# A change to a kernel

A Trainium2 kernel in raw Bass. Each change is traced through the code before it is run; then its result is given, and at the end why.

## The inputs

The reference program's inputs, by name, type and shape:

~~~text
x: float32 [32, 128, 128]
ctx_2048: float32 [32, 128, 256]
L0_attn_attn_mask: int32 [2, 256]
L0_attn_W_q: float32 [16, 128, 64]
L0_attn_W_k: float32 [16, 128, 64]
L0_attn_W_v: float32 [16, 128, 64]
L0_attn_W_o: float32 [16, 64, 128]
L0_attn_b_q: float32 [16, 64]
L0_attn_b_k: float32 [16, 64]
L0_attn_b_v: float32 [16, 64]
L0_attn_b_o: float32 [128]
L0_attn_ln_w: float32 [128]
L0_attn_ln_b: float32 [128]
L0_xattn_w_qkv: float32 [384, 128]
L0_xattn_w_proj: float32 [128, 128]
L0_xattn_b_proj: float32 [128]
L0_ffn_gate_w: float32 [8, 128]
L0_ffn_gate_proj_w: float32 [8, 256, 128]
L0_ffn_up_proj_w: float32 [8, 256, 128]
L0_ffn_down_proj_w: float32 [8, 128, 256]
~~~

## The kernel

This version passes the check below. Parts that the changes do not touch are left out, as marked.

~~~python
from contextlib import ExitStack
import concourse.bass as bass
from concourse import mybir
F32 = mybir.dt.float32
BF16 = mybir.dt.bfloat16
F16 = mybir.dt.float16
I32 = mybir.dt.int32
ALU = mybir.AluOpType
ACT = mybir.ActivationFunctionType
AX_X = mybir.AxisListType.X
P = 128
NB = 32
D = 128
H = 16
E1 = 64
PAIRS = H // 2
G1 = 4
HPG = H // G1
E2 = D // H
HALVES = 2
UNITS = 4
ROWS = 32
SHIFT = 16.0
X2_SCALE = 16.0
W2_SCALE = 16.0
QKV_SCALE = X2_SCALE * W2_SCALE
KEYS2 = 2 * P
NE = 8
HID = 256
HT = HID // P
TOPK = 2
TOKENS = NB * P
CAPACITY = int(1.25 * TOKENS / NE)
CB = 4
NC = NB // CB
LISTS = TOPK * NE
LT = CAPACITY // P
SLOTS = LISTS * CAPACITY
ROW = D + 2
NOWHERE = 1 << 20
CHUNKS = ((0, 3), (3, 2))
UNITS_OF_ROWS = LISTS * len(CHUNKS)
YB = 5
ROUTED = ((0, 6), (6, 6), (12, 6), (18, 6), (24, 4), (28, 2), (30, 1), (31, 1))
RANKS = 3 * P + NE
EPS = 1e-5
X1_SCALE = 16.0
NORM_SCALE = 256.0
W_SCALE = 256.0
H_SCALE = 16.0
Z_SCALE = 4.0
MASKED = -3.0e38
def weight_banks(e):
    return ((0, 1), (2, 3), (4, 5), (0, 1))[e] if e < 4 else (5, 5)
def routed(b, lag):
    return [(t, b0, n) for t, (b0, n) in enumerate(ROUTED) if b == b0 + n + 2 + lag]
def scattered(b, g):
    return [(t, b0 + q // 2, q % 2) for t, (b0, n) in enumerate(ROUTED)
            for q in (4 * (b - b0 - n - 5) + g,) if 0 <= q < 2 * n]
def unit_of(n):
    l, c = divmod(n, len(CHUNKS))
    first, tiles = CHUNKS[c]
    return l, c, l % NE, l // NE, first, tiles
def rows_sent(n):
    return 16 * sum(unit_of(m)[5] for m in range(n % YB, n + 1, YB))
def peel(body, b, steps):
    body(b, b % 2, lambda k: 0 <= b + k < NB, steps)
def run_batches(eng, first, last, body, steps, after={}):
    for b in range(first, 3):
        peel(body, b, steps)
        if b in after:
            after[b]()
    for b in range(3, last):
        peel(body, b, steps)
def run_joined(self_attention, cross_attention):
    for b, ahead in ((NB - 2, -2), (NB - 1, -1)):
        for g in range(G1):
            peel(self_attention, b, (g,))
            peel(cross_attention, ahead, (g,))
    peel(self_attention, NB, range(G1))
def unit_heads(u):
    return [(t, l) for t in (2 * (u // 2), 2 * (u // 2) + 1) for l in (2 * (u % 2), 2 * (u % 2) + 1)]
def back(b, parity, g, k, n):
    off, unit = divmod(g - k, n)
    return off, unit, (parity + off) % 2
def build(nc, x, ctx, W_q, W_k, W_v, W_o, b_q, b_k, b_v, b_o, ln_w, ln_b, w_qkv, w_proj, b_proj,
          gate_w, gate_proj_w, up_proj_w, down_proj_w, out):
    es = ExitStack()
    with es:
        def sb(name, shape, dt=F32):
            return es.enter_context(nc.sbuf_tensor(name, shape, dt))
        def sem(name):
            return es.enter_context(nc.semaphore(name))
        es.enter_context(nc.allow_non_contiguous_dma(reason="small weights and biases, loaded once"))
        x_all = sb("x_all", [P, NB, D])
# ... lines 96 to 133 left out
        running = sb("running", [P, 2, LISTS])
        limit = sb("limit", [P, LISTS])
        blank = sb("blank", [P, ROW], I32)
        rev_i = sb("rev_i", [P, NE], I32)
        rev = sb("rev", [P, NE])
        raw_s = sb("raw_s", [P, 5, P])
        raw_gu = sb("raw_gu", [P, 2 * NE * HT, P])
# ... lines 141 to 198 left out
        slot_ids = sb("slot_ids", [P, LISTS, LT], I32)
        slot_weights = sb("slot_weights", [P, LISTS, LT])
        idle = sb("idle", [P, 1])
        rows_in = w1[:, :, :, :, :].rearrange("p a i h e -> p (a i h e)").bitcast(F32)[:, 0:3 * LT * ROW].rearrange(
            "p (a j w) -> p a j w", a=3, w=ROW)
# ... lines 204 to 207 left out
        h_hi, h_lo = hidden[:, 0, :, :, :], hidden[:, 1, :, :, :]
        y_sb = wo_all[:, :, :, :].rearrange("p a t q -> p (a t q)")[:, 0:YB * 3 * D].rearrange(
            "p (a j d) -> p a j d", a=YB, j=3)
        y_in = raw_gu
        bv_wide = probsT[:, 0:2, :].rearrange("p a q -> p (a q)")
        z_aug = zT[:, 0:4, :].rearrange("p t q -> p (t q)")
        raw_d = kT[:, :, :, :].rearrange("p a t q -> p (a t) q")
        ps = [es.enter_context(nc.psum_tensor(f"ps{i}", [P, 512], F32)) for i in range(8)]
        slots = nc.dram_tensor("slots", (SLOTS, ROW), F32).ap()
        y_part = [nc.dram_tensor(f"y_part{k}", (TOKENS, D), F32).ap() for k in range(TOPK)]
        alone = sem("alone")
        const_filled = sem("const_filled"); const_ready = sem("const_ready"); masks_ready = sem("masks_ready")
        x_first_loaded = sem("x_first_loaded"); x_rest_loaded = sem("x_rest_loaded")
# ... lines 221 to 230 left out
        raw_experts_loaded = sem("raw_experts_loaded"); raw_s_transposed = sem("raw_s_transposed")
        raw_s_taken = sem("raw_s_taken"); weights_high = sem("weights_high")
        weights_transposed = sem("weights_transposed"); weights_split = sem("weights_split")
        blank_ready = sem("blank_ready"); slots_blank = sem("slots_blank"); y_zeroed = sem("y_zeroed")
        sa_stats = sem("sa_stats"); sa_mean_var = sem("sa_mean_var"); sa_var_eps = sem("sa_var_eps")
        sa_rstd = sem("sa_rstd")
        sa_bias_added = sem("sa_bias_added"); sa_norm = sem("sa_norm")
# ... lines 238 to 274 left out
        hidden_ready = sem("hidden_ready"); hidden_high = sem("hidden_high"); hidden_split = sem("hidden_split")
        expert_output = sem("expert_output"); y_ready = sem("y_ready")
        y_sent = [sem(f"y_sent{i}") for i in range(YB)]
        y_loaded = [sem(f"y_loaded{i}") for i in range(NC)]; y_added = sem("y_added")
        stored = sem("stored")
        block = es.enter_context(nc.Block())
        out_r = out.rearrange("b t d -> t b d")
        def bcast(ap, n):
            return ap.unsqueeze(2).to_broadcast([ap.shape[0], ap.shape[1], n])
        @block.sync
        def _(sp):
            xr = x.rearrange("b t d -> t b d")
            sp.dma_start(x_all[:, 0:4, :], xr[:, 0:4, :]).then_inc(x_first_loaded, 16)
            for dst, src, loaded in ((wq, W_q, qkv_loaded[0]), (wk, W_k, qkv_loaded[1]), (wv, W_v, qkv_loaded[2])):
                sp.dma_start(dst[:, :, :], src.rearrange("h d e -> d h e")).then_inc(loaded, 16)
            for a in range(2):
                wo_r = W_o.rearrange("(t a) e d -> a e t d", a=2)
                sp.dma_start(wo[64 * a:64 * a + 64, :, :], wo_r[a]).then_inc(wo_loaded, 16)
            sp.dma_start(raw_s[:, 0:3, :], w_qkv.rearrange("(c p) d -> p c d", p=P)).then_inc(raw_s_loaded, 16)
            sp.dma_start(raw_s[:, 3, :], w_proj).then_inc(raw_s_loaded, 16)
            sp.dma_start(raw_s[0:NE, 4, :], gate_w).then_inc(raw_s_loaded, 16)
            sp.dma_start(x_all[:, 4:NB, :], xr[:, 4:NB, :]).then_inc(x_rest_loaded, 16)
            sp.wait_ge(blank_ready, 3)
            sp.dma_start(slots.rearrange("(p j) w -> p j w", p=P),
                         blank[:, :].bitcast(F32).unsqueeze(1).to_broadcast([P, SLOTS // P, ROW])).then_inc(slots_blank, 16)
            for k in range(TOPK):
                sp.dma_start(y_part[k].rearrange("(p j) d -> p j d", p=P),
                             blank[:, 0:D].bitcast(F32).unsqueeze(1).to_broadcast([P, NB, D])).then_inc(y_zeroed, 16)
            def context(b, parity, valid, steps):
                if valid(1):
                    n, np_ = b + 1, (parity + 1) % 2
                    if valid(0):
                        sp.wait_ge(context_loaded, 16 * n)
                    if valid(-1):
                        sp.wait_ge(ca_context_keys, n - 1)
                        sp.wait_ge(ca_context_values, n - 1)
                    sp.dma_start(ctx_row[:, np_, :], ctx[n, :, :]).then_inc(context_loaded, 16)
            run_batches(sp, -1, NB - 1, context, None)
            sp.wait_ge(sa_z_in_bank, HALVES * NB)
            tiles = NE * HT
            sp.dma_start(raw_gu[:, 0:tiles, :],
                         gate_proj_w.rearrange("e (c p) d -> p (e c) d", p=P)).then_inc(raw_experts_loaded, 16)
            sp.dma_start(raw_gu[:, tiles:2 * tiles, :],
                         up_proj_w.rearrange("e (c p) d -> p (e c) d", p=P)).then_inc(raw_experts_loaded, 16)
            sp.dma_start(raw_d.rearrange("p (e c) h -> p e (c h)", c=HT),
                         down_proj_w.rearrange("e d h -> d e h")).then_inc(raw_experts_loaded, 16)
            def wait_sent(last):
                for n in range(max(0, last - YB + 1), last + 1):
                    sp.wait_ge(y_sent[n % YB], rows_sent(n))
            def load_output(k):
                yr = y_part[k].rearrange("(b p) d -> p b d", p=P)
                for c in range(NC):
                    if k > 0:
                        sp.wait_ge(y_added, c + 1)
                    sp.dma_start(y_in[:, CB * c:CB * c + CB, :], yr[:, CB * c:CB * c + CB, :]).then_inc(y_loaded[c], 16)
            sp.wait_ge(rows_scattered, 16 * NB * TOPK)
            for l in range(LISTS):
                if l >= 3:
                    sp.wait_ge(xg_in_bank, 2 * (l - 3) + 2)
                    sp.wait_ge(meta_taken, 2 * (l - 3) + 2)
                if l == NE + 5:
                    wait_sent(2 * NE - 1)
                    load_output(0)
                own = slots[l * CAPACITY:(l + 1) * CAPACITY, :].rearrange("(p j) w -> p j w", p=P)
                sp.dma_start(rows_in[:, l % 3, :, :], own).then_inc(rows_loaded[l % 3], 16)
            wait_sent(UNITS_OF_ROWS - 1)
            load_output(1)
            for c in range(NC):
                sp.wait_ge(y_added, NC + c + 1)
                sp.dma_start(out_r[:, CB * c:CB * c + CB, :], x_all[:, CB * c:CB * c + CB, :]).then_inc(stored, 16)
            sp.wait_ge(stored, 16 * NC)
        @block.gpsimd
        def _(pool):
# ... lines 348 to 354 left out
            nc.gpsimd.affine_select(out=ident[:, :], in_=ident[:, :], compare_op=ALU.not_equal, fill=1.0,
                                    base=0, pattern=[[-1, P]], channel_multiplier=1).then_inc(const_ready, 1)
            nc.gpsimd.affine_select(out=causal[:, :, :], in_=causal[:, :, :], compare_op=ALU.is_ge,
                                    fill=MASKED, base=0, pattern=[[0, HPG], [-1, P]],
                                    channel_multiplier=1).then_inc(const_ready, 1)
            nc.gpsimd.affine_select(out=hmask[:, :, :], in_=hmask[:, :, :], compare_op=ALU.is_ge, fill=0.0, base=0,
                                    pattern=[[-32, 4], [-E2, 4]], channel_multiplier=1).then_inc(const_ready, 1)
            nc.gpsimd.iota(rev_i[:, :], pattern=[[-1, NE]], base=NE, channel_multiplier=0).then_inc(const_ready, 1)
            nc.gpsimd.affine_select(out=upto[:, :], in_=upto[:, :], compare_op=ALU.is_ge, fill=0.0, base=0,
                                    pattern=[[1, P]], channel_multiplier=-1).then_inc(const_ready, 1)
            pool.wait_ge(const_ready, 5)
            nc.gpsimd.tensor_copy(rev[:, :], rev_i[:, :]).then_inc(const_ready, 1)
            nc.gpsimd.affine_select(out=hmask[:, :, :], in_=hmask[:, :, :], compare_op=ALU.is_ge, fill=0.0, base=E2 - 1,
                                    pattern=[[32, 4], [E2, 4]], channel_multiplier=-1).then_inc(const_ready, 1)
            nc.gpsimd.tensor_copy(ident_b[:, :], ident[:, :]).then_inc(const_ready, 1)
            nc.gpsimd.tensor_copy(ident_h[:, :], ident[:, :]).then_inc(const_ready, 1)
            def self_attention(b, parity, valid, steps):
                for g in steps:
# ... lines 373 to 387 left out
                    if valid(2):
                        n = b + 2
                        if g == 0:
                            pool.wait_ge(sa_mean_var, n + 1)
                            pool.sem_inc(alone)
                            nc.gpsimd.tensor_scalar(ve[:, 0:1], mv[:, 0, 1:2], 1.0 + EPS, EPS ** 2,
                                                    ALU.mult, ALU.add).then_inc(sa_var_eps, 1)
                            pool.wait_ge(sa_var_eps, n + 1)
                            nc.gpsimd.tensor_tensor(rstd[:, 0:1], ve[:, 0:1], neg_half[:, :],
                                                    ALU.pow).then_inc(sa_rstd, 1)
                    if valid(0) and g == 3:
                        if not valid(-1):
                            pool.wait_ge(bo_ready, 1)
                        pool.wait_ge(sa_norm, b + 1)
                        nc.gpsimd.tensor_tensor(x_all[:, b, :], x_all[:, b, :], bo[:, :], ALU.add).then_inc(sa_bias_added, 1)
            def cross_attention(b, parity, valid, steps):
                for g in steps:
# ... lines 405 to 413 left out
                    if g == 1 and valid(-3):
# ... lines 415 to 417 left out
                        nc.gpsimd.tensor_scalar(ve[:, 3:4], mv[:, 3, 1:2], EPS, NORM_SCALE ** -2,
                                                ALU.add, ALU.mult).then_inc(ff_var_eps, 1)
                        pool.wait_ge(ff_var_eps, n + 1)
                        nc.gpsimd.tensor_tensor(rstd[:, 3:4], ve[:, 3:4], neg_half[:, :], ALU.pow).then_inc(ff_rstd, 1)
# ... lines 422 to 427 left out
                    if g == 2 and valid(2):
                        n = b + 2
                        pool.wait_ge(ca_mean_var, n + 1)
                        pool.sem_inc(alone)
                        nc.gpsimd.tensor_scalar(ve[:, 2:3], mv[:, 2, 1:2], EPS, None, ALU.add).then_inc(ca_var_eps, 1)
                        pool.wait_ge(ca_var_eps, n + 1)
                        nc.gpsimd.tensor_tensor(rstd[:, 2:3], ve[:, 2:3], neg_half[:, :], ALU.pow).then_inc(ca_rstd, 1)
# ... lines 435 to 459 left out
                    if g == 3 and valid(2):
                        n = b + 2
                        pool.wait_ge(ca_norm, n + 1)
                        nc.gpsimd.tensor_tensor(x_all[:, n, :], x_all[:, n, :], bp[:, :], ALU.add).then_inc(ca_bias_added, 1)
                    for t, m, k in scattered(b, g):
                        pool.wait_ge(slots_ready, t + 1)
                        pool.wait_ge(row_weights_ready, t + 1)
                        pool.wait_ge(ff_x_split, m + 1)
                        pool.wait_ge(slots_blank, 16)
                        nc.gpsimd.indirect_dma_start(slots, bass.IndirectOffsetOnAxis(ap=slot[:, m, k:k + 1], axis=0),
                                                     rows[:, m, k:k + ROW], None, bounds_check=SLOTS - 1,
                                                     oob_is_err=False).then_inc(rows_scattered, 16)
            def prepare():
                nc.gpsimd.memset(va[:, :, :, :, :], 0.0).then_inc(values_zeroed, 1)
                nc.gpsimd.memset(keys4[:, :, :, :], SHIFT)
                nc.gpsimd.memset(padded[:, :, :, :], 0.0)
                nc.gpsimd.memset(blank[:, 0:D], 0).then_inc(blank_ready, 1)
                nc.gpsimd.memset(blank[:, D:ROW], NOWHERE).then_inc(blank_ready, 1)
                nc.gpsimd.iota(row_ids, pattern=[[P, NB]], base=0, channel_multiplier=1).then_inc(blank_ready, 1)
                nc.gpsimd.iota(base_i[:, :], pattern=[[CAPACITY, LISTS]], base=-1, channel_multiplier=0).then_inc(blank_ready, 1)
                pool.wait_ge(blank_ready, 4)
                nc.gpsimd.tensor_copy(running[:, 0, :], base_i[:, :]).then_inc(blank_ready, 1)
                pool.wait_ge(blank_ready, 5)
                nc.gpsimd.tensor_scalar(limit[:, :], running[:, 0, :], float(CAPACITY), None, ALU.add).then_inc(blank_ready, 1)
                pool.wait_ge(values_zeroed, 1)
                nc.gpsimd.memset(va[:, :, :, :, E2:E2 + 1], 1.0).then_inc(values_zeroed, 1)
                pool.wait_ge(values_zeroed, 2)
                pool.wait_ge(row_biases_loaded, 32)
            run_batches(pool, -2, NB - 2, self_attention, range(G1), {-2: prepare})
            run_joined(self_attention, cross_attention)
            run_batches(pool, 0, NB + 6, cross_attention, range(UNITS))
            pool.wait_ge(y_zeroed, 16 * TOPK)
            def keep_meta(l):
                k = l // NE
                pool.wait_ge(rows_loaded[l % 3], 16 * (l // 3 + 1))
                nc.gpsimd.tensor_copy(slot_ids[:, l, :], rows_in[:, l % 3, :, ROW - 1 - k].bitcast(I32)).then_inc(meta_taken, 1)
                nc.gpsimd.tensor_copy(slot_weights[:, l, :], rows_in[:, l % 3, :, k * (ROW - 1)]).then_inc(meta_taken, 1)
            for l in range(3):
                keep_meta(l)
            for n in range(UNITS_OF_ROWS):
                l, c, e, k, first, tiles = unit_of(n)
                pool.wait_ge(meta_taken, 2 * l + 2)
                pool.wait_ge(y_ready, n + 1)
                for j in range(tiles):
                    nc.gpsimd.indirect_dma_start(y_part[k], bass.IndirectOffsetOnAxis(ap=slot_ids[:, l, first + j:first + j + 1], axis=0),
                                                 y_sb[:, n % YB, j, :], None, bounds_check=TOKENS - 1,
                                                 oob_is_err=False).then_inc(y_sent[n % YB], 16)
                if c == 0 and l + 3 < LISTS:
                    keep_meta(l + 3)
        @block.scalar
        def _(act):
            act.dma_start(raw_ln[0:1, :], ln_w.rearrange("(o n) -> o n", o=1)).then_inc(ln_loaded, 16)
            act.dma_start(raw_ln[1:2, :], ln_b.rearrange("(o n) -> o n", o=1)).then_inc(ln_loaded, 16)
            for i, src in enumerate((b_q, b_k, b_v)):
                act.dma_start(raw_b[:, i, :], src.rearrange("(t a) e -> t (a e)", a=2)).then_inc(biases_loaded, 16)
            act.dma_start(bo[:, :], b_o.rearrange("(o n) -> o n", o=1).to_broadcast([P, D])).then_inc(row_biases_loaded, 16)
            act.dma_start(bp[:, :], b_proj.rearrange("(o n) -> o n", o=1).to_broadcast([P, D])).then_inc(row_biases_loaded, 16)
            for i, w in enumerate((wq, wk, wv)):
                act.wait_ge(qkv_loaded[i], 16)
# ... lines 519 to 522 left out
                def copy_transposed(g):
                    off, u, _ = back(b, parity, g, 2, G1)
                    if valid(off):
                        act.wait_ge(sa_pT_in_bank, G1 * (b + off) + u + 1)
                        nc.scalar.copy(probsT[:, u, :], ps[6][:, :]).then_inc(sa_pT_taken, 1)
                def exponentials(u):
                    if valid(0):
                        act.wait_ge(sa_max, G1 * b + u + 1)
                        for i in range(HPG):
                            last = nc.scalar.activation(probs[:, u, i * P:(i + 1) * P],
                                                        ps[u][:, i * P:(i + 1) * P], ACT.Exp,
                                                        bias=nmax[:, u, i:i + 1])
                        last.then_inc(sa_exp, 1)
# ... lines 536 to 612 left out
            def take_weights(e, part):
                bank = ps[weight_banks(e)[part]]
                tiles = (slice(0, 2 * HT), slice(2 * HT, 3 * HT))[part]
                act.wait_ge(weights_transposed, 2 * e + part + 1)
                nc.scalar.activation(w_hi[:, e, tiles, :], bank[:, 0:(tiles.stop - tiles.start) * P], ACT.Copy,
                                     scale=W_SCALE).then_inc(weights_high, 1)
# ... lines 619 to 628 left out
            def take_rows(l):
                act.wait_ge(xg_in_bank, 2 * l + 1)
                first, tiles = CHUNKS[0]
                nc.scalar.copy(xg[:, l % 2, :, 0:tiles * P], ps[4][:, 0:tiles * P].bitcast(F16).rearrange(
                    "p (a q) -> p a q", a=2)).then_inc(xg_taken, 1)
# ... lines 634 to 652 left out
        def _(dve):
            dve.wait_ge(ln_transposed, 1)
            nc.vector.tensor_scalar(lnwb[:, :], ps[1][:, 0:2], X1_SCALE, None, ALU.mult).then_inc(ln_ready, 1)
            dve.wait_ge(ln_ready, 1)
            def self_attention(b, parity, valid, steps):
                def maximum(u):
                    if valid(0):
                        dve.wait_ge(sa_scores, HALVES * b + u // 2 + 1)
                        nc.vector.reduce_max(nmax[:, u, :], ps[u][:, :].rearrange("p (h k) -> p h k", h=HPG),
                                             AX_X, negate=True).then_inc(sa_max, 1)
                def sums(off, u):
                    if valid(off):
                        t = G1 * (b + off) + u
                        dve.wait_ge(sa_exp, t + 1)
                        nc.vector.reduce_sum(rsum[:, u, :], probs[:, u, :].rearrange("p (h k) -> p h k", h=HPG),
                                             AX_X).then_inc(sa_sums, 1)
                        dve.wait_ge(sa_sums, t + 1)
                        nc.vector.reciprocal(rinv[:, u, :], rsum[:, u, :]).then_inc(sa_inverse_sums, 1)
                for g in steps:
                    if g == 3 and valid(2):
# ... lines 673 to 675 left out
                        nc.vector.tensor_scalar(xT[:, :], ps[7][:, 0:P], lnwb[:, 0:1], lnwb[:, 1:2],
                                                ALU.mult, ALU.add).then_inc(sa_xT_taken, 1)
                    if g == 0:
                        maximum(0)
# ... lines 680 to 731 left out
            def prepare():
                dve.wait_ge(biases_transposed, 1)
                nc.vector.tensor_scalar(bq[:, :], ps[1][:, 0:PAIRS], E1 ** -0.5, None, ALU.mult)
                nc.vector.tensor_copy(bk[:, :], ps[1][:, PAIRS:2 * PAIRS])
                nc.vector.tensor_copy(bv[:, :], ps[1][:, 2 * PAIRS:3 * PAIRS]).then_inc(biases_ready, 1)
                dve.wait_ge(biases_ready, 1)
                for i, w in enumerate((wq, wk, wv)):
                    dve.wait_ge(w1_high_ready, i + 1)
                    nc.vector.scalar_tensor_tensor(out=w1_lo[:, i, :, :], in0=w[:, :, :], scalar=W_SCALE,
                                                   in1=w1_hi[:, i, :, :], op0=ALU.mult,
                                                   op1=ALU.subtract).then_inc(w1_low_ready, 1)
            def prepare_cross():
# ... lines 744 to 776 left out
                nc.vector.tensor_scalar(low_k[:, :], jmask[:, 1:2], -1.0 / QKV_SCALE, None, ALU.mult)
                nc.vector.tensor_scalar(k_bias[:, :], jmask[:, 3:4], SHIFT, None, ALU.mult).then_inc(masks_ready, 1)
                dve.wait_ge(masks_ready, 2)
                dve.wait_ge(values_zeroed, 2)
            def pack(dst, part, bank):
                return nc.vector.scalar_tensor_tensor(out=dst, in0=bank, scalar=1.0 / QKV_SCALE, in1=part,
                                                      op0=ALU.mult, op1=ALU.add)
            r_count = [0]
            def then(ins):
                r_count[0] += 1
                ins.then_inc(routing_step, 1)
                dve.wait_ge(routing_step, r_count[0])
            def shift(t, b0, n):
                own = slice(b0, b0 + n)
                then(nc.vector.reduce_max(rt_a[:, 0:n], logits[:, own, :], AX_X))
                nc.vector.tensor_tensor(gates[:, 0:n, :], logits[:, own, :], bcast(rt_a[:, 0:n], NE),
                                        ALU.subtract).then_inc(logits_shifted, 1)
# ... lines 794 to 811 left out
            def weigh(t, b0, n):
                own, a, r = slice(b0, b0 + n), pair_sum[:, 0:n], pair_inv[:, 0:n]
                then(nc.vector.tensor_tensor(a, topw[:, own, 0], topw[:, own, 1], ALU.add))
                then(nc.vector.scalar_tensor_tensor(out=a, in0=total[:, own], scalar=1e-9, in1=a, op0=ALU.mult, op1=ALU.add))
                dve.wait_ge(chosen_ready, t + 1)
                then(nc.vector.reciprocal(r, a))
                for k, column in enumerate((0, ROW)):
                    last = nc.vector.scalar_tensor_tensor(out=rows[:, own, column], in0=topw[:, own, k],
                                                          scalar=1.0 / (H_SCALE * W_SCALE), in1=r, op0=ALU.mult, op1=ALU.mult)
                last.then_inc(row_weights_ready, 1)
            def place(t, b0, n):
# ... lines 823 to 827 left out
                else:
                    dve.wait_ge(blank_ready, 6)
                bank = ps[7][:, RANKS:RANKS + (n + 1) * LISTS].rearrange("p (b c) -> p b c", c=LISTS)
                then(nc.vector.tensor_tensor(rk, bank[:, 0:n, :], now.unsqueeze(1).to_broadcast([P, n, LISTS]), ALU.add))
                nc.vector.tensor_tensor(after, bank[:, n, :], now, ALU.add).then_inc(ranks_taken, 1)
                then(nc.vector.tensor_tensor(ov, rk, limit[:, :].unsqueeze(1).to_broadcast([P, n, LISTS]), ALU.is_gt))
                then(nc.vector.scalar_tensor_tensor(out=ov, in0=ov, scalar=float(NOWHERE), in1=rk, op0=ALU.mult, op1=ALU.add))
# ... lines 835 to 837 left out
            def cross_attention(b, parity, valid, steps):
                near = 6 if valid(0) else 4
                for g in steps:
# ... lines 841 to 881 left out
                    if g == 0 and valid(-3):
# ... lines 883 to 885 left out
                        nc.vector.tensor_tensor(x_all[:, n, :], ps[7][:, P:2 * P], x_all[:, n, :],
                                                ALU.add).then_inc(ca_residual, 1)
                        dve.wait_ge(ca_residual, n + 1)
                        dve.sem_inc(alone)
                        nc.vector.bn_stats(bst[:, 3, :], x_all[:, n, :]).then_inc(ff_stats, 1)
                        dve.wait_ge(ff_stats, n + 1)
                        dve.sem_inc(alone)
                        nc.vector.bn_aggr(mv[:, 3, :], bst[:, 3, :]).then_inc(ff_mean_var, 1)
                    if g == 0 and valid(2):
                        n = b + 2
                        dve.sem_inc(alone)
                        nc.vector.bn_stats(bst[:, 2, :], x_all[:, n, :]).then_inc(ca_stats, 1)
                        dve.wait_ge(ca_stats, n + 1)
                        dve.sem_inc(alone)
# ... lines 900 to 931 left out
            def split_weights(e, part):
                bank = ps[weight_banks(e)[part]]
                tiles = (slice(0, 2 * HT), slice(2 * HT, 3 * HT))[part]
                dve.wait_ge(weights_high, 2 * e + part + 1)
                nc.vector.scalar_tensor_tensor(out=w_lo[:, e, tiles, :],
                                               in0=bank[:, 0:(tiles.stop - tiles.start) * P].rearrange("p (c q) -> p c q", q=P),
                                               scalar=W_SCALE, in1=w_hi[:, e, tiles, :], op0=ALU.mult,
                                               op1=ALU.subtract).then_inc(weights_split, 1)
            def take_rows(l):
                dve.wait_ge(xg_in_bank, 2 * l + 2)
                first, tiles = CHUNKS[1]
                nc.vector.tensor_copy(xg[:, l % 2, :, first * P:CAPACITY], ps[4][:, 0:tiles * P].bitcast(F16).rearrange(
                    "p (a q) -> p a q", a=2)).then_inc(xg_taken, 1)
            def weigh_output(n):
                l, c, e, k, first, tiles = unit_of(n)
                dve.wait_ge(expert_output, n + 1)
                if n >= YB:
                    dve.wait_ge(y_sent[n % YB], rows_sent(n - YB))
                dve.wait_ge(meta_taken, 2 * l + 2)
                weight = slot_weights[:, l, first:first + tiles]
                nc.vector.tensor_tensor(y_sb[:, n % YB, 0:tiles, :],
                                        ps[6 + c][:, 0:tiles * D].rearrange("p (j d) -> p j d", d=D),
                                        bcast(weight, D), ALU.mult).then_inc(y_ready, 1)
            def add_output(k, c):
                own = slice(CB * c, CB * c + CB)
                dve.wait_ge(y_loaded[c], 16 * (k + 1))
                nc.vector.tensor_tensor(x_all[:, own, :], x_all[:, own, :], y_in[:, own, :], ALU.add).then_inc(y_added, 1)
            for e in range(4):
                split_weights(e, 0)
                split_weights(e, 1)
            take_rows(0)
            for n in range(UNITS_OF_ROWS):
                l, c, e, k, first, tiles = unit_of(n)
                width = tiles * P
                for i in range(HT):
# ... lines 967 to 978 left out
                dve.wait_ge(hidden_high, n + 1)
                nc.vector.tensor_tensor(h_lo[:, n % 4, :, 0:width], hT[:, n % 2, :, 0:width], h_hi[:, n % 4, :, 0:width],
                                        ALU.subtract).then_inc(hidden_split, 1)
                if 0 <= n - 2 * NE - 7 < NC:
                    add_output(0, n - 2 * NE - 7)
            weigh_output(UNITS_OF_ROWS - 2)
            weigh_output(UNITS_OF_ROWS - 1)
            for c in range(NC):
                if c > 0:
                    dve.wait_ge(y_added, NC + c)
                else:
                    dve.wait_ge(y_added, NC)
                add_output(1, c)
        @block.tensor
        def _(pe):
            def mm(o, l, r, start=True, stop=True, **kw):
                return nc.tensor.matmul(o, l, r, start=start, stop=stop, **kw)
            def self_attention(b, parity, valid, steps):
                for g in steps:
# ... lines 998 to 1045 left out
                    if g == 3 and valid(-1):
# ... lines 1047 to 1052 left out
                        if not valid(1):
                            pe.wait_ge(ca_xT_taken, 1 if valid(0) else 2)
                        for i in range(PAIRS):
                            for k, (z, w) in enumerate(((zT_hi, wo_hi), (zT_hi, wo_lo), (zT_lo, wo_hi))):
# ... lines 1057 to 1084 left out
            def prepare():
                pe.wait_ge(biases_loaded, 48)
                pe.wait_ge(ln_ready, 1)
                for i in range(3):
                    last = nc.tensor.transpose(ps[1][:, PAIRS * i:PAIRS * (i + 1)], raw_b[:, i, :],
                                               ident[0:PAIRS, 0:PAIRS])
                last.then_inc(biases_transposed, 1)
            def prepare_cross():
                pe.wait_ge(raw_s_loaded, 16 * 3)
                for i in range(4):
                    last = nc.tensor.transpose(ps[3][:, i * P:(i + 1) * P], raw_s[:, i, :], ident[:, :])
                last.then_inc(raw_s_transposed, 1)
                nc.tensor.transpose(ps[6][:, P:P + NE], raw_s[0:NE, 4, :], ident[0:NE, 0:NE]).then_inc(raw_s_transposed, 1)
                pe.wait_ge(bv_wide_ready, 1)
                pe.wait_ge(wo_loaded, 32)
                for i in range(PAIRS):
                    last = mm(ps[6][:, 0:P], bv_wide[:, i * P:(i + 1) * P], wo[:, i, :], i == 0, i == PAIRS - 1)
                last.then_inc(bv_wo_summed, 1)
# ... lines 1103 to 1133 left out
            def scores(b, g):
                if g == 0:
                    pe.wait_ge(ca_keys_taken, b + 1)
                    pe.wait_ge(ca_k_packed, b + 1)
                    pe.wait_ge(ca_q_packed, b + 1)
                if g > 0 or b > 0:
                    pe.wait_ge(ca_max, UNITS * b + g)
                for i, (t, l) in enumerate(unit_heads(g)):
                    r = slice(ROWS * l, ROWS * l + ROWS)
                    last = mm(ps[i % 2][:, (i // 2) * KEYS2:(i // 2 + 1) * KEYS2], q_part[r, b % 2, t, :],
                              kT2[r, b % 3, t, :])
                last.then_inc(ca_scores, 1)
# ... lines 1146 to 1159 left out
            def transpose_weights(e, part):
                bank = ps[weight_banks(e)[part]]
                if e >= 3:
                    pe.wait_ge(weights_split, 2 if e == 3 else 2 * e + part)
                if part == 0:
                    for i in range(HT):
# ... lines 1166 to 1172 left out
            def cross_attention(b, parity, valid, steps):
                n = b + 1
                near = 6 if valid(0) else 4
                for g in steps:
# ... lines 1177 to 1232 left out
                    if g == 2 and valid(-3):
                        pe.wait_ge(ff_norm, b - 2)
                        pe.wait_ge(ca_residual, b - 2)
                        nc.tensor.transpose(ps[7][:, 2 * P:3 * P], xn3[:, :], ident[:, :]).then_inc(ff_xT_in_bank, 1)
                    if g == 3 and valid(1):
# ... lines 1238 to 1287 left out
            def transpose_rows(l, c):
                first, tiles = CHUNKS[c]
                bank = ps[4][:, 0:tiles * P].bitcast(F16)
                pe.wait_ge(rows_loaded[l % 3], 16 * (l // 3 + 1))
                if 2 * l + c > 0:
                    pe.wait_ge(xg_taken, 2 * l + c)
# ... lines 1294 to 1302 left out
            def down(n):
                l, c, e, k, first, tiles = unit_of(n)
                pe.wait_ge(hidden_split, n + 1)
                if n >= 2:
                    pe.wait_ge(y_ready, n - 1)
                for j in range(tiles):
                    for i in range(HT):
                        own = slice(j * P, (j + 1) * P)
                        for r, (h, v) in enumerate(((h_hi, w_hi), (h_hi, w_lo), (h_lo, w_hi))):
                            last = mm(ps[6 + c][:, own], h[:, n % 4, i, own], v[:, e, 2 * HT + i, :],
                                      i == 0 and r == 0, i == HT - 1 and r == 2)
                last.then_inc(expert_output, 1)
            transpose_rows(0, 0)
            transpose_rows(0, 1)
            for n in range(UNITS_OF_ROWS):
# ... lines 1318 to 1321 left out
                if k == 0:
                    pe.wait_ge(weights_split, max(2 * e + 2, 8))
                for i in range(HT):
                    if n > 0:
# ... lines 1326 to 1341 left out
_INS = ["x", "ctx_2048", "L0_attn_W_q", "L0_attn_W_k", "L0_attn_W_v", "L0_attn_W_o", "L0_attn_b_q", "L0_attn_b_k",
        "L0_attn_b_v", "L0_attn_b_o", "L0_attn_ln_w", "L0_attn_ln_b", "L0_xattn_w_qkv", "L0_xattn_w_proj",
        "L0_xattn_b_proj", "L0_ffn_gate_w", "L0_ffn_gate_proj_w", "L0_ffn_up_proj_w", "L0_ffn_down_proj_w"]
def kernel(**inputs):
# ... lines 1346 to 1349 left out
    arrays, args = {}, []
    for name in _INS:
        a = np.ascontiguousarray(inputs[name])
        arrays[f"in_{name}"] = a
        args.append(nc.dram_tensor(f"in_{name}", a.shape, mybir.dt.from_np(a.dtype), kind="ExternalInput").ap())
    args.append(nc.dram_tensor("out_x", (NB, P, D), F32, kind="ExternalOutput").ap())
    build(nc, *args)
    return run_bass_kernel_spmd(nc, [arrays], core_ids=[0]).results[0]["out_x"]
~~~

## The check

Each version is built for the chip and then run in the instruction-level simulator with its race detector on. The run must end, and the outputs must be finite and agree with the reference within bounds. A version can fail by a data race, a semaphore race, a deadlock, NaN or inf, wrong values, a read of memory that it has not written, or a refusal by the build. The simulator fills memory that was never written with NaN and refuses most reads of bytes that still belong to an earlier tile. The race detector takes semaphore waits and drains, with what follows from them, as order. Queue order serves between TensorE's matmuls and transposes, except in the row-tile case below; on another engine it does not order a compute instruction's write after an earlier compute instruction's read, whatever the distance. It also counts as data races, when nothing orders them, two engines on one PSUM bank and 32-partition quadrant, reads included; two matmuls from different row tiles of one tiling mode into one bank and quadrant; and two Pool instructions in which different Q7 cores both read or both write the same 16 partitions, the cores being counted from each operand's start partition. A wait on an engine's compute instruction covers its earlier compute instructions. Most reads of SBUF or PSUM bytes last written under another tensor's name are refused, padding included.

## Change 1, to the kernel above

~~~diff
--- before.py
+++ after.py
@@ -208,13 +208,12 @@
         h_hi, h_lo = hidden[:, 0, :, :, :], hidden[:, 1, :, :, :]
         y_sb = wo_all[:, :, :, :].rearrange("p a t q -> p (a t q)")[:, 0:YB * 3 * D].rearrange(
             "p (a j d) -> p a j d", a=YB, j=3)
-        y_in = raw_gu
         bv_wide = probsT[:, 0:2, :].rearrange("p a q -> p (a q)")
         z_aug = zT[:, 0:4, :].rearrange("p t q -> p (t q)")
         raw_d = kT[:, :, :, :].rearrange("p a t q -> p (a t) q")
         ps = [es.enter_context(nc.psum_tensor(f"ps{i}", [P, 512], F32)) for i in range(8)]
         slots = nc.dram_tensor("slots", (SLOTS, ROW), F32).ap()
-        y_part = [nc.dram_tensor(f"y_part{k}", (TOKENS, D), F32).ap() for k in range(TOPK)]
+        out_rows = out.rearrange("b t d -> (b t) d")
         alone = sem("alone")
         const_filled = sem("const_filled"); const_ready = sem("const_ready"); masks_ready = sem("masks_ready")
         x_first_loaded = sem("x_first_loaded"); x_rest_loaded = sem("x_rest_loaded")
@@ -231,7 +230,7 @@
         raw_experts_loaded = sem("raw_experts_loaded"); raw_s_transposed = sem("raw_s_transposed")
         raw_s_taken = sem("raw_s_taken"); weights_high = sem("weights_high")
         weights_transposed = sem("weights_transposed"); weights_split = sem("weights_split")
-        blank_ready = sem("blank_ready"); slots_blank = sem("slots_blank"); y_zeroed = sem("y_zeroed")
+        blank_ready = sem("blank_ready"); slots_blank = sem("slots_blank")
         sa_stats = sem("sa_stats"); sa_mean_var = sem("sa_mean_var"); sa_var_eps = sem("sa_var_eps")
         sa_rstd = sem("sa_rstd")
         sa_bias_added = sem("sa_bias_added"); sa_norm = sem("sa_norm")
@@ -275,10 +274,9 @@
         hidden_ready = sem("hidden_ready"); hidden_high = sem("hidden_high"); hidden_split = sem("hidden_split")
         expert_output = sem("expert_output"); y_ready = sem("y_ready")
         y_sent = [sem(f"y_sent{i}") for i in range(YB)]
-        y_loaded = [sem(f"y_loaded{i}") for i in range(NC)]; y_added = sem("y_added")
         stored = sem("stored")
         block = es.enter_context(nc.Block())
-        out_r = out.rearrange("b t d -> t b d")
+        out_r = out[0:NB, :, :].rearrange("b t d -> t b d")
         def bcast(ap, n):
             return ap.unsqueeze(2).to_broadcast([ap.shape[0], ap.shape[1], n])
         @block.sync
@@ -295,11 +293,12 @@
             sp.dma_start(raw_s[0:NE, 4, :], gate_w).then_inc(raw_s_loaded, 16)
             sp.dma_start(x_all[:, 4:NB, :], xr[:, 4:NB, :]).then_inc(x_rest_loaded, 16)
             sp.wait_ge(blank_ready, 3)
-            sp.dma_start(slots.rearrange("(p j) w -> p j w", p=P),
-                         blank[:, :].bitcast(F32).unsqueeze(1).to_broadcast([P, SLOTS // P, ROW])).then_inc(slots_blank, 16)
-            for k in range(TOPK):
-                sp.dma_start(y_part[k].rearrange("(p j) d -> p j d", p=P),
-                             blank[:, 0:D].bitcast(F32).unsqueeze(1).to_broadcast([P, NB, D])).then_inc(y_zeroed, 16)
+            for l in range(LISTS):
+                sp.dma_start(slots[l * CAPACITY:(l + 1) * CAPACITY, :].rearrange("(p j) w -> p j w", p=P),
+                             blank[:, :].bitcast(F32).unsqueeze(1).to_broadcast([P, LT, ROW])).then_inc(slots_blank, 16)
+            def store(c):
+                sp.wait_ge(ca_residual, CB * c + CB)
+                sp.dma_start(out_r[:, CB * c:CB * c + CB, :], x_all[:, CB * c:CB * c + CB, :]).then_inc(stored, 16)
             def context(b, parity, valid, steps):
                 if valid(1):
                     n, np_ = b + 1, (parity + 1) % 2
@@ -309,6 +308,8 @@
                         sp.wait_ge(ca_context_keys, n - 1)
                         sp.wait_ge(ca_context_values, n - 1)
                     sp.dma_start(ctx_row[:, np_, :], ctx[n, :, :]).then_inc(context_loaded, 16)
+                if b >= 8 and b % CB == 0:
+                    store((b - 8) // CB)
             run_batches(sp, -1, NB - 1, context, None)
             sp.wait_ge(sa_z_in_bank, HALVES * NB)
             tiles = NE * HT
@@ -318,30 +319,15 @@
                          up_proj_w.rearrange("e (c p) d -> p (e c) d", p=P)).then_inc(raw_experts_loaded, 16)
             sp.dma_start(raw_d.rearrange("p (e c) h -> p e (c h)", c=HT),
                          down_proj_w.rearrange("e d h -> d e h")).then_inc(raw_experts_loaded, 16)
-            def wait_sent(last):
-                for n in range(max(0, last - YB + 1), last + 1):
-                    sp.wait_ge(y_sent[n % YB], rows_sent(n))
-            def load_output(k):
-                yr = y_part[k].rearrange("(b p) d -> p b d", p=P)
-                for c in range(NC):
-                    if k > 0:
-                        sp.wait_ge(y_added, c + 1)
-                    sp.dma_start(y_in[:, CB * c:CB * c + CB, :], yr[:, CB * c:CB * c + CB, :]).then_inc(y_loaded[c], 16)
+            for c in range((NB - 9) // CB - 1, NC):
+                store(c)
             sp.wait_ge(rows_scattered, 16 * NB * TOPK)
             for l in range(LISTS):
                 if l >= 3:
                     sp.wait_ge(xg_in_bank, 2 * (l - 3) + 2)
                     sp.wait_ge(meta_taken, 2 * (l - 3) + 2)
-                if l == NE + 5:
-                    wait_sent(2 * NE - 1)
-                    load_output(0)
                 own = slots[l * CAPACITY:(l + 1) * CAPACITY, :].rearrange("(p j) w -> p j w", p=P)
                 sp.dma_start(rows_in[:, l % 3, :, :], own).then_inc(rows_loaded[l % 3], 16)
-            wait_sent(UNITS_OF_ROWS - 1)
-            load_output(1)
-            for c in range(NC):
-                sp.wait_ge(y_added, NC + c + 1)
-                sp.dma_start(out_r[:, CB * c:CB * c + CB, :], x_all[:, CB * c:CB * c + CB, :]).then_inc(stored, 16)
             sp.wait_ge(stored, 16 * NC)
         @block.gpsimd
         def _(pool):
@@ -465,7 +451,7 @@
                         pool.wait_ge(slots_ready, t + 1)
                         pool.wait_ge(row_weights_ready, t + 1)
                         pool.wait_ge(ff_x_split, m + 1)
-                        pool.wait_ge(slots_blank, 16)
+                        pool.wait_ge(slots_blank, 16 * LISTS)
                         nc.gpsimd.indirect_dma_start(slots, bass.IndirectOffsetOnAxis(ap=slot[:, m, k:k + 1], axis=0),
                                                      rows[:, m, k:k + ROW], None, bounds_check=SLOTS - 1,
                                                      oob_is_err=False).then_inc(rows_scattered, 16)
@@ -474,7 +460,7 @@
                 nc.gpsimd.memset(keys4[:, :, :, :], SHIFT)
                 nc.gpsimd.memset(padded[:, :, :, :], 0.0)
                 nc.gpsimd.memset(blank[:, 0:D], 0).then_inc(blank_ready, 1)
-                nc.gpsimd.memset(blank[:, D:ROW], NOWHERE).then_inc(blank_ready, 1)
+                nc.gpsimd.iota(blank[:, D:ROW], pattern=[[0, ROW - D]], base=TOKENS, channel_multiplier=1).then_inc(blank_ready, 1)
                 nc.gpsimd.iota(row_ids, pattern=[[P, NB]], base=0, channel_multiplier=1).then_inc(blank_ready, 1)
                 nc.gpsimd.iota(base_i[:, :], pattern=[[CAPACITY, LISTS]], base=-1, channel_multiplier=0).then_inc(blank_ready, 1)
                 pool.wait_ge(blank_ready, 4)
@@ -488,24 +474,21 @@
             run_batches(pool, -2, NB - 2, self_attention, range(G1), {-2: prepare})
             run_joined(self_attention, cross_attention)
             run_batches(pool, 0, NB + 6, cross_attention, range(UNITS))
-            pool.wait_ge(y_zeroed, 16 * TOPK)
-            def keep_meta(l):
-                k = l // NE
-                pool.wait_ge(rows_loaded[l % 3], 16 * (l // 3 + 1))
-                nc.gpsimd.tensor_copy(slot_ids[:, l, :], rows_in[:, l % 3, :, ROW - 1 - k].bitcast(I32)).then_inc(meta_taken, 1)
-                nc.gpsimd.tensor_copy(slot_weights[:, l, :], rows_in[:, l % 3, :, k * (ROW - 1)]).then_inc(meta_taken, 1)
-            for l in range(3):
-                keep_meta(l)
+            def all_sent(last):
+                for n in range(last - YB + 1, last + 1):
+                    pool.wait_ge(y_sent[n % YB], rows_sent(n))
+            pool.wait_ge(stored, 16 * NC)
             for n in range(UNITS_OF_ROWS):
                 l, c, e, k, first, tiles = unit_of(n)
+                if n == UNITS_OF_ROWS // TOPK:
+                    all_sent(n - 1)
                 pool.wait_ge(meta_taken, 2 * l + 2)
                 pool.wait_ge(y_ready, n + 1)
                 for j in range(tiles):
-                    nc.gpsimd.indirect_dma_start(y_part[k], bass.IndirectOffsetOnAxis(ap=slot_ids[:, l, first + j:first + j + 1], axis=0),
-                                                 y_sb[:, n % YB, j, :], None, bounds_check=TOKENS - 1,
-                                                 oob_is_err=False).then_inc(y_sent[n % YB], 16)
-                if c == 0 and l + 3 < LISTS:
-                    keep_meta(l + 3)
+                    nc.gpsimd.indirect_dma_start(out_rows, bass.IndirectOffsetOnAxis(ap=slot_ids[:, l, first + j:first + j + 1], axis=0),
+                                                 y_sb[:, n % YB, j, :], None, bounds_check=TOKENS + P - 1,
+                                                 compute_op=ALU.add).then_inc(y_sent[n % YB], 16)
+            all_sent(UNITS_OF_ROWS - 1)
         @block.scalar
         def _(act):
             act.dma_start(raw_ln[0:1, :], ln_w.rearrange("(o n) -> o n", o=1)).then_inc(ln_loaded, 16)
@@ -942,6 +925,11 @@
                 first, tiles = CHUNKS[1]
                 nc.vector.tensor_copy(xg[:, l % 2, :, first * P:CAPACITY], ps[4][:, 0:tiles * P].bitcast(F16).rearrange(
                     "p (a q) -> p a q", a=2)).then_inc(xg_taken, 1)
+            def keep_meta(l):
+                k = l // NE
+                dve.wait_ge(rows_loaded[l % 3], 16 * (l // 3 + 1))
+                nc.vector.tensor_copy(slot_ids[:, l, :], rows_in[:, l % 3, :, ROW - 1 - k].bitcast(I32)).then_inc(meta_taken, 1)
+                nc.vector.tensor_copy(slot_weights[:, l, :], rows_in[:, l % 3, :, k * (ROW - 1)]).then_inc(meta_taken, 1)
             def weigh_output(n):
                 l, c, e, k, first, tiles = unit_of(n)
                 dve.wait_ge(expert_output, n + 1)
@@ -952,14 +940,12 @@
                 nc.vector.tensor_tensor(y_sb[:, n % YB, 0:tiles, :],
                                         ps[6 + c][:, 0:tiles * D].rearrange("p (j d) -> p j d", d=D),
                                         bcast(weight, D), ALU.mult).then_inc(y_ready, 1)
-            def add_output(k, c):
-                own = slice(CB * c, CB * c + CB)
-                dve.wait_ge(y_loaded[c], 16 * (k + 1))
-                nc.vector.tensor_tensor(x_all[:, own, :], x_all[:, own, :], y_in[:, own, :], ALU.add).then_inc(y_added, 1)
             for e in range(4):
                 split_weights(e, 0)
                 split_weights(e, 1)
             take_rows(0)
+            for l in range(3):
+                keep_meta(l)
             for n in range(UNITS_OF_ROWS):
                 l, c, e, k, first, tiles = unit_of(n)
                 width = tiles * P
@@ -979,16 +965,10 @@
                 dve.wait_ge(hidden_high, n + 1)
                 nc.vector.tensor_tensor(h_lo[:, n % 4, :, 0:width], hT[:, n % 2, :, 0:width], h_hi[:, n % 4, :, 0:width],
                                         ALU.subtract).then_inc(hidden_split, 1)
-                if 0 <= n - 2 * NE - 7 < NC:
-                    add_output(0, n - 2 * NE - 7)
+                if c == 1 and l + 3 < LISTS:
+                    keep_meta(l + 3)
             weigh_output(UNITS_OF_ROWS - 2)
             weigh_output(UNITS_OF_ROWS - 1)
-            for c in range(NC):
-                if c > 0:
-                    dve.wait_ge(y_added, NC + c)
-                else:
-                    dve.wait_ge(y_added, NC)
-                add_output(1, c)
         @block.tensor
         def _(pe):
             def mm(o, l, r, start=True, stop=True, **kw):
@@ -1352,6 +1332,6 @@
         a = np.ascontiguousarray(inputs[name])
         arrays[f"in_{name}"] = a
         args.append(nc.dram_tensor(f"in_{name}", a.shape, mybir.dt.from_np(a.dtype), kind="ExternalInput").ap())
-    args.append(nc.dram_tensor("out_x", (NB, P, D), F32, kind="ExternalOutput").ap())
+    args.append(nc.dram_tensor("out_x", (NB + 1, P, D), F32, kind="ExternalOutput").ap())
     build(nc, *args)
-    return run_bass_kernel_spmd(nc, [arrays], core_ids=[0]).results[0]["out_x"]
+    return run_bass_kernel_spmd(nc, [arrays], core_ids=[0]).results[0]["out_x"][0:NB]
~~~

### Trace

1. Hunks in order.
 - `y_in` and `y_part` go; `out_rows` is a row view of `out`.
 - `y_zeroed`, `y_loaded` and `y_added` go. `out_r` covers blocks 0..31 of a 33-block `out`.
 - SP blanks `slots` with 16 DMAs, one per list, on `slots_blank`.
 - New `store(c)` writes `x_all` chunks to `out_r`, with `stored` += 16. It is called inside `context` and again after it.
 - SP loses `wait_sent`, `load_output` and the final stores.
 - Pool's scatter waits `slots_blank` 16 * LISTS. Blank ids become TOKENS + p by iota.
 - `keep_meta` moves from Pool to DVE. Pool's output scatter accumulates into `out_rows` after `stored` >= 16 * NC, with `all_sent` between the two k.
 - DVE loses `add_output`. `out_x` has 33 blocks and the last is cut off on return.

2. Blanking. `slots_blank` receives 16 DMAs of 16 = 256, and the wait is 16 * 16 = 256, so it asks for all of them. Each list has 640 rows = 128 x 5, and LT = 5 matches `[P, LT, ROW]`. The later loads of `slots` wait `rows_scattered` 16 * 64, whose scatters come after that wait. Closed.

3. `blank_ready`. The memset of columns 0:128, the iota of 128:130 and the iota of `row_ids` still give three increments before SP's wait for 3, and the later waits for 4 and 5 count the same instructions. The iota writes I32 into an I32 tensor on Pool. The operands are legal.

4. Layout of ids. For k = 0, the id is column 129 and the weight column 0. For k = 1, the id is column 128 and the weight column 129. A blank row in list l at slot 5p + j lands in partition p and tile j, with id 4096 + p. Within one scatter (fixed j) the ids are therefore distinct, as the Trainium skill's DMA page requires of an indirect accumulate. The largest is 4223 = TOKENS + P - 1, inside 33 * 128 = 4224 rows. Blank weights are 0 for k = 0 and a subnormal for k = 1, so products stay finite for the finite rows seen.

5. `keep_meta` on DVE. Lists 0..2 are kept before the loop; list l + 3 is kept at c == 1 of list l. Does SP's load of list 3 need something later than that? It waits `xg_in_bank` 2 and `meta_taken` 2, both supplied by list 0. `keep_meta(3)` comes at n = 1, after the load is enabled by PE's transposes of list 0. `weigh_output(n)` for list 3 needs `meta_taken` 8, which `keep_meta(3)` supplies. DVE's own wait there comes after its own increments in program order. No cycle shows in the printed lines; lines 967 to 978 are left out.

6. Can `store` inside `context` block SP for ever? At b = 8, context 9 is already issued, then `store(0)` waits `ca_residual` 4. That is residual n = 3, made in cross body b = 6. At b = 28, context 29 is issued and c = 5 waits 24, made in body 26. Contexts run three ahead of the body, and the printed structure shows no need for more. The left-out cross bodies decide the exact lead.

7. Is `x_all` final at `ca_residual`? The bias add on Pool (n = b + 2) precedes the residual (n = b - 3), and the DVE line that writes `x_all[:, n, :]` carries the increment itself. The removed `add_output` was the only printed later writer. The printed compute accesses after it are bn_stats reads. This source is settled.

8. Which chunks are stored? `run_batches(sp, -1, NB - 1, context, None)` runs b = -1..30. The condition `b >= 8 and b % CB == 0` holds at b = 8, 12, 16, 20, 24, 28, giving c = 0, 1, 2, 3, 4, 5. The following loop is `for c in range((NB - 9) // CB - 1, NC)`: 23 // 4 = 5, minus 1 = 4, so c = 4, 5, 6, 7. Chunks 4 and 5 are stored twice, making ten DMAs and a final `stored` of 160.

9. Does anything order the two stores of chunk 4? The first is issued at b = 24: `out_r[:, 16:20, :]`. The second, after the loop, writes the same DRAM bytes. Between them SP waits on `context_loaded`, `ca_context_keys`, `ca_context_values`, `ca_residual` and `sa_z_in_bank`; none is raised by the first store. The first wait on `stored` on SP is the last line of its block. The Trainium skill's DMA page says two DMAs on one queue or engine are not ordered in completion and that only the completion semaphore gives order. So, with no wait on `stored` between them, the two writes of the same DRAM range are likely unordered; the equal bytes do not supply the missing order. Chunk 5 is likely the same, between b = 28 and the tail.

10. What does `pool.wait_ge(stored, 16 * NC)` prove? It asks for 128 out of 160. Increments from the ten DMAs can meet it while the stores of chunks 6 or 7 are still writing. Pool's accumulates into `out_rows` touch those rows, so this wait does not order their read-modify-write against a plain store. The wait can also be met by different increments, a semaphore fault, but it sits later than the second store of chunk 4.

11. Order between scatters. `all_sent(15)` at n = 16 waits units 11..15, whose cumulative counts cover all units of k = 0, so token rows are added once per k with a wait between. Blank rows differ: the tiles j = 0, 1, 2 of one unit all add into rows 4096 + p for blank partitions, with no wait between. At most 8192 of 10240 slots are filled, so blanks exist. When a list holds fewer than 635 rows, its last partition has blanks in every tile. The DMA page warns that accumulates of the same bytes need the semaphore in between. This is a second unordered pair in DRAM, later in time.

12. Block 32 of `out` is read by those accumulates, and no printed instruction writes it first. Whether the output starts as NaN or zero is not printed. A possible read of unwritten memory, also later than step 9.

13. Weighing. The repeated stores of chunks 4 and 5 are certain and met first, before the routed experts start. The short wait on `stored`, the blank-row accumulates and the unwritten block all follow. The forecast is a data race in DRAM on `out`, with a semaphore race as the nearest alternative report.

Verdict before the run: it fails with a data race (chance of passing: 6 in 100).

### Result

The version failed with a semaphore race.

~~~text
SemaphoreRace: Pool (I-2543) waits for semaphore $240 stored >= 128, which can be met by SP (I-219) (incremented it to 112), SP (I-221) (incremented it to 128) and also by SP (I-223) (incremented it to 144), SP (I-225) (incremented it to 160): on hardware the wait may pass after either.
~~~

## Trying a fix

Step 10 found this fault, on step 8's count. Pool's I-2543 is the wait for 128; SP's I-219 and I-221 are the repeated stores, I-223 and I-225 those of chunks 6 and 7. The tail loop must start at 6, which also removes step 9's overlap.

~~~diff
--- before.py
+++ after.py
@@ -320,5 +320,5 @@
             sp.dma_start(raw_d.rearrange("p (e c) h -> p e (c h)", c=HT),
                          down_proj_w.rearrange("e d h -> d e h")).then_inc(raw_experts_loaded, 16)
-            for c in range((NB - 9) // CB - 1, NC):
+            for c in range((NB - 2) // CB - 1, NC):
                 store(c)
             sp.wait_ge(rows_scattered, 16 * NB * TOPK)
~~~

The last batch is b = 30, so the start becomes 30 // 4 - 1 = 6: chunks 0 to 5 inside context, 6 and 7 after it. Eight stores give exactly 128, what both waits on stored ask for, and no range of out is stored twice. The blank-row accumulates into block 32 and that block's missing first write remain; either could now show. The rows are discarded, so a pass is more likely than not. Chance of passing: 77 in 100.

The patched version failed with a data race.

~~~text
RaceCondition: Single-core race (core 0)
READ(out_x) without proper synchronization with prior op WRITE(out_x) that updates y_sent0 to 16, but this READ only waited on y_sent0 >= 0. Both are SDMA packets (numbered per (queue, engine) ring, over the whole run, in the order their producers registered them): prior is packet #64 on SWDGE queue 0 (qPoolDynamic) engine 8; current is packet #65 on SWDGE queue 0 (qPoolDynamic) engine 8: same ring (engine 8), but no packet from #64 up to (not including) #65 carries DMB, and a bit on the later packet itself orders nothing before it. Remedy: DMB on the earlier packet (or one between them) if th [cut]
[cut]
~~~

### A second try, on top of the first

The first fault is gone: the semaphore race on stored no longer shows, and a fault that it hid does. The cut message sets packet #65's READ of out_x against packet #64's WRITE, which raises y_sent0 to 16. That value belongs to unit 0, tile 0; tile 1 waits only for y_sent0 >= 0. The blank id TOKENS + p depends on the partition alone, so blank slots of several tiles, and of later units, likely add into one row. The line with compute_op set this off: an add reads its destination. Pool must wait for each scatter before the next; all_sent at n = 16 comes too late. A wait in the j loop covers tiles and units alike. Step 12's missing first write of block 32 is mended too, counted on stored.

~~~diff
--- before.py
+++ after.py
@@ -297,4 +297,5 @@
                 sp.dma_start(slots[l * CAPACITY:(l + 1) * CAPACITY, :].rearrange("(p j) w -> p j w", p=P),
                              blank[:, :].bitcast(F32).unsqueeze(1).to_broadcast([P, LT, ROW])).then_inc(slots_blank, 16)
+            sp.dma_start(out[NB, :, :], blank[:, 0:D].bitcast(F32)).then_inc(stored, 16)
             def store(c):
                 sp.wait_ge(ca_residual, CB * c + CB)
@@ -329,5 +330,5 @@
                 own = slots[l * CAPACITY:(l + 1) * CAPACITY, :].rearrange("(p j) w -> p j w", p=P)
                 sp.dma_start(rows_in[:, l % 3, :, :], own).then_inc(rows_loaded[l % 3], 16)
-            sp.wait_ge(stored, 16 * NC)
+            sp.wait_ge(stored, 16 * (NC + 1))
         @block.gpsimd
         def _(pool):
@@ -478,5 +479,5 @@
                 for n in range(last - YB + 1, last + 1):
                     pool.wait_ge(y_sent[n % YB], rows_sent(n))
-            pool.wait_ge(stored, 16 * NC)
+            pool.wait_ge(stored, 16 * (NC + 1))
             for n in range(UNITS_OF_ROWS):
                 l, c, e, k, first, tiles = unit_of(n)
@@ -489,4 +490,5 @@
                                                  y_sb[:, n % YB, j, :], None, bounds_check=TOKENS + P - 1,
                                                  compute_op=ALU.add).then_inc(y_sent[n % YB], 16)
+                    pool.wait_ge(y_sent[n % YB], rows_sent(n) - 16 * (tiles - 1 - j))
             all_sent(UNITS_OF_ROWS - 1)
         @block.scalar
~~~

For unit 0 the waits ask for 16, 32 and 48, each the full count of the scatters issued so far on that semaphore, so no later increment can meet them. Every add then reads landed rows, within a unit and across units. The zero store makes nine DMAs, 144 on stored, and both waits ask for 144. What remains is a further hidden fault, such as in the left-out DVE lines around keep_meta; no new cycle shows. Chance of passing: 80 in 100.

The patched version passed the check.

The pass confirms both mends together; the patched version was not run on a chip. Waiting after each scatter cures the race in `out`, since the shared blank ids need that order. The printed part of the message names no row, so that the two packets met on a blank row is inferred from the ids. It gives up all overlap between Pool's scatters and leaves both `all_sent` calls redundant. The zero store of block 32 is unproven: the earlier race message did not name a missing first write.

## Why change 1 failed

The message states the rule: a wait must not be able to pass on increments other than the ones it stands for. The Trainium skill's DMA page supports it: DMAs on one queue finish in no fixed order, and a shared count can fill early. Before the change eight stores raised `stored` to 128, the full total, and Pool did not wait on it.

The second rule is that an accumulate reads its destination, so it needs the completion of any earlier write to the same bytes. One ring does not order a read after an earlier write. Before the change the scatters only wrote, and the id `NOWHERE` with `oob_is_err=False` kept blank slots out of `y_part`.

On a chip the short wait alone could pass while chunk 6 or 7 is still being stored. No run shows how often. SP's own last wait, also 128, was short as well. An addition lost between blank slots alone would fall in block 32, which is cut off on return.

The trace in hindsight. The short wait was found in steps 8 and 10, but step 13 ranked it second. Step 10 set it aside with "it sits later than the second store of chunk 4", assuming that the two stores of the same bytes by one queue are unordered and so are reported first. The trace did not check that, and the message, which names the repeated stores I-219 and I-221, reports no data race between the two stores. The printed count, 160 raised against `16 * NC` = 128, with nothing ordering the last two stores after the wait or after the completion of the first eight, already gave the semaphore race.

Step 11's suspicion was borne out: with the first fault mended, the next run reported a race between accumulates into `out_x`. Step 4 spoke of distinct ids within one scatter, which is right but does not cover different j. As for step 12's suspicion, neither failing run reported an unwritten read, and the patched version writes block 32 first.

To carry over. When a loop of DMAs is split in two, count the total number of increments and compare it with every wait on that semaphore; a total above the awaited value lets later transfers stand in for earlier ones, unless they are ordered after the wait or after the increments that it counts. When a scatter becomes an accumulate, check for shared rows between scatters as well as within one.
